# A change to a kernel

A Trainium2 kernel in raw Bass. Each change is traced through the code before it is run; then its result is given, and at the end why.

## The inputs

From the reference program:

~~~python
kernel_name = 'mk_perceiver_d2_seqx_r4_086a09'
~~~

The reference program's inputs, by name, type and shape:

~~~text
x: float32 [4, 256, 256]
ctx_1024: float32 [4, 4096, 256]
_lenS2: int32 [4]
L0_xattn_ln_gamma: float32 [256]
L0_xattn_ln_beta: float32 [256]
L0_xattn_w_q: float32 [256, 1024]
L0_xattn_w_kv: float32 [256, 2048]
L0_xattn_w_out: float32 [1024, 256]
L0_xattn_b_out: float32 [256]
L0_xattn_gate: float32 [1]
L0_attn_w_qkv: float32 [256, 768]
L0_attn_b_qkv: float32 [768]
L0_attn_w_out: float32 [256, 256]
L0_attn_b_out: float32 [256]
L0_ffn_w1s: float32 [256, 1024]
L0_ffn_w2s: float32 [256, 1024]
L0_ffn_w3s: float32 [1024, 256]
L0_ffn_W1: float32 [8, 256, 1024]
L0_ffn_W2: float32 [8, 256, 1024]
L0_ffn_W3: float32 [8, 1024, 256]
L0_ffn_Wg: float32 [256, 8]
L1_xattn_Wq: float32 [256, 256]
L1_xattn_Wk: float32 [256, 256]
L1_xattn_Wv: float32 [256, 256]
L1_xattn_Wo: float32 [256, 256]
L1_attn_W_qkv: float32 [256, 768]
L1_attn_W_proj: float32 [256, 256]
L1_attn_b_proj: float32 [256]
L1_attn_lambda_q1: float32 [8]
L1_attn_lambda_k1: float32 [8]
L1_attn_lambda_q2: float32 [8]
L1_attn_lambda_k2: float32 [8]
L1_attn_subln_w: float32 [16]
L1_ffn_gate_w: float32 [32, 256]
L1_ffn_e_bias: float32 [32]
L1_ffn_up_w: float32 [32, 128, 256]
L1_ffn_down_w: float32 [32, 256, 128]
L1_ffn_shared_up_w: float32 [512, 256]
L1_ffn_shared_down_w: float32 [256, 512]
~~~

## The kernel

This version passes the check below. Parts that the changes do not touch are left out, as marked.

~~~python
from contextlib import ExitStack
import numpy as np
import concourse.bass as bass
from concourse import mybir
F32 = mybir.dt.float32
F32R = mybir.dt.float32r
I32 = mybir.dt.int32
ALU = mybir.AluOpType
ACT = mybir.ActivationFunctionType
AX = mybir.AxisListType
P = 128
B = 4
SQ = 256
SK = 4096
D = 256
KD = D // P
TOK = B * SQ
NT = TOK // P
EPS = 1e-5
class Scope:
    def __init__(self, nc, stack, prefix, start=0):
        self.nc, self.stack, self.prefix, self.start = nc, stack, prefix, start
    def sb(self, name, shape, dt=F32):
        return self.stack.enter_context(self.nc.sbuf_tensor(f"{self.prefix}_{name}", shape, dt))
    def ps(self, name, shape, dt=F32):
        return self.stack.enter_context(self.nc.psum_tensor(f"{self.prefix}_{name}", shape, dt))
    def sem(self, name, ahead=0):
        handle = self.nc.alloc_semaphore(name=f"{self.prefix}_{name}")
        if self.start + ahead:
            self.nc.gpsimd.sem_inc(handle, self.start + ahead)
        return handle
def normalize_and_transpose(nc, name, x, xT, ident, affine=None, twice=False, rows=None):
# ... lines 33 to 51 left out
        block = stack.enter_context(nc.Block())
# ... lines 53 to 55 left out
            def _(sp):
                sp.dma_start(gb[:, 0, :], affine[0].partition_broadcast(P)).then_inc(affine_in, 16)
                sp.dma_start(gb[:, 1, :], affine[1].partition_broadcast(P)).then_inc(affine_in, 16)
# ... lines 59 to 91 left out
        def _(pe):
            for t in range(NT):
                pe.wait_ge(xn_ready, t + 1)
                if t >= 2:
                    pe.wait_ge(evacuated, t - 1)
                for k in range(KD):
                    ins = pe.transpose(pt[t % 2][:, k * P:(k + 1) * P], xn[:, t, k * P:(k + 1) * P], ident[:, :])
                ins.then_inc(transposed, 1)
        @block.scalar
        def _(act):
            for n in range(norms):
                act.wait_ge(inv_ready, n + 1)
                act.activation(rstd[:, :], inv[:, :], ACT.Sqrt).then_inc(root_ready, 1)
            for t in range(NT):
                act.wait_ge(transposed, t + 1)
                act.activation(xT[:, :, t * P:(t + 1) * P], pt[t % 2][:, 0:D].rearrange("p (k n) -> p k n", k=KD),
                               ACT.Copy).then_inc(evacuated, 1)
# ... lines 109 to 118 left out
        w_in = s.sem("w_in")
        q_done = s.sem("q_done")
        q_scaled = s.sem("q_scaled")
        high_ready = s.sem("high_ready")
        low_ready = s.sem("low_ready")
        high_out = [s.sem(f"high_out{i}") for i in range(2)]
        low_out = [s.sem(f"low_out{i}") for i in range(2)]
        block = stack.enter_context(nc.Block())
# ... lines 127 to 140 left out
        def _(pe):
            pe.wait_ge(w_in, 16)
            for n, (m, h) in enumerate(units):
                if n >= 2:
                    pe.wait_ge(q_scaled, n - 1)
                for k in range(KD):
                    ins = pe.matmul(pq[n % 2][:, :], wq[:, k, m * P:(m + 1) * P], xT[:, k, h * 512:(h + 1) * 512],
                                    start=(k == 0), stop=(k == KD - 1))
                ins.then_inc(q_done, 1)
# ... lines 150 to 161 left out
        def _(dve):
            for n in range(len(units)):
                dve.wait_ge(high_ready, n + 1)
                if n >= 2:
                    dve.wait_ge(low_out[n % 2], 16 * (n // 2))
                dve.tensor_tensor(low[n % 2][:, :], qs[n % 2][:, :], high[n % 2][:, :].bitcast(F32),
                                  ALU.subtract).then_inc(low_ready, 1)
PAIRS = 8
CH = SK // P
CG = SK // 512
UN = CH // 2
RING = 4
def wide_attention(nc, ctxT, w_kv, q_high, q_low, ctx_split, w_split, o_out, ident, ones):
# ... lines 175 to 178 left out
    ST = CH // 2
    LAST = ST * G
    BANKS = 3
# ... lines 182 to 185 left out
        land = [s.sb(f"land{i}", [P, KD, 512]) for i in range(2)]
# ... lines 187 to 191 left out
        keys = [[s.sb(f"keys{i}{h}", [P, SK], F32R) for h in range(2)] for i in range(2)]
# ... lines 193 to 201 left out
        mx = s.sb("mx", [P, 2, 2, CG])
        mrow = s.sb("mrow", [P, 4])
# ... lines 204 to 208 left out
        ps_s = [s.ps(f"ps_s{i}", [P, 512]) for i in range(BANKS)]
        ps_m = s.ps("ps_m", [P, 2, 512])
# ... lines 211 to 215 left out
        high_ready, low_ready = s.sem("high_ready"), s.sem("low_ready")
# ... lines 217 to 221 left out
        w_high, w_low = s.sem("w_high"), s.sem("w_low")
# ... lines 223 to 225 left out
        vproj_done, v_ready = s.sem("vproj_done"), s.sem("v_ready")
        init_done, s_ready, exp_done, pv_done, summed = (s.sem(n) for n in ("init_done", "s_ready", "exp_done", "pv_done", "summed"))
        m_done, m_taken, m_link, neg_ready = (s.sem(n) for n in ("m_done", "m_taken", "m_link", "neg_ready"))
# ... lines 229 to 231 left out
        block = stack.enter_context(nc.Block())
# ... lines 233 to 573 left out
            def take_values(q, hb):
                dve.wait_ge(vproj_done, 2 * CG * q + hb + 1)
                if q:
                    dve.wait_ge(pv_done, (2 * q - 1) * ST + hb + 1)
                dve.tensor_copy(values[:, 2 * hb:2 * hb + 2, :], ps_v[:, :].rearrange("p (c n) -> p c n", c=2)).then_inc(v_ready, 1)
# ... lines 579 to 679 left out
def project_out(nc, name, oT, inner, w, x, bias=None, gate=None):
    blocks = inner // P
    in_dram = len(oT.shape) == 2
    with nc.cleanup_on_exit(), ExitStack() as stack:
# ... lines 684 to 691 left out
        w_in = s.sem("w_in")
# ... lines 693 to 697 left out
        added = s.sem("added")
        block = stack.enter_context(nc.Block())
# ... lines 700 to 723 left out
            def _(act):
                act.wait_ge(row_in, 32)
                act.activation(tanh_sb[:, :], gate_sb[:, :], ACT.Tanh).then_inc(tanh_ready, 1)
        @block.vector
        def _(dve):
# ... lines 729 to 733 left out
            for t in range(NT):
                dve.wait_ge(product, t + 1)
                if t >= 2:
                    dve.wait_ge(added, t - 1)
# ... lines 738 to 743 left out
                dve.scalar_tensor_tensor(x[:, t, :], y[t % 2][:, :], scale, x[:, t, :],
                                         ALU.mult, ALU.add).then_inc(added, 1)
def narrow_attention(nc, ctx_split, w_k, w_v, lens, q_high, q_low, k_rows, edges, o_out, ident, consts):
    DH = 16
    W = 2 * DH
    HEAD = 64
    KEYS = 4
    ROWS = KEYS + 3 * DH
    ST = CH // 2
    VW = DH + 1
# ... lines 754 to 760 stand in the diff
    with nc.cleanup_on_exit(), ExitStack() as stack:
        s = Scope(nc, stack, "na", 1)
        w_land = s.sb("w_land", [P, 2, KD, D])
        w_high = s.sb("w_high", [P, 2, KD, D], F32R)
        w_low = s.sb("w_low", [P, 2, KD, D], F32R)
# ... lines 766 to 769 left out
        keys = [s.sb(f"keys{i}", [P, SK], F32R) for i in range(2)]
        v_all = [s.sb(f"v_all{i}", [P, CH, H, VW]) for i in range(2)]
        probs = s.sb("probs", [P, RP, 2 * SQ])
        q = [s.sb(f"q{i}", [P, SQ], F32R) for i in range(3)]
        key_index = s.sb("key_index", [P, 512])
        offsets = s.sb("offsets", [P, CG])
        ends = s.sb("ends", [P, B, CG])
# ... lines 777 to 790 stand in the diff
        edge_index, edge_sb = spare[:, 0:SK], spare[:, SK:2 * SK].bitcast(F32R)
        w_in, const_in, edge_in = s.sem("w_in"), s.sem("const_in"), s.sem("edge_in")
        sel_in = s.sem("sel_in")
# ... lines 794 to 798 left out
        kp_done, masked, hi_ready, lo_ready = (s.sem(n) for n in ("kp_done", "masked", "hi_ready", "lo_ready"))
        hi_stored = [s.sem(f"hi_stored{m}") for m in range(2)]
        lo_stored = [s.sem(f"lo_stored{m}") for m in range(2)]
        vp_done, v_ready = s.sem("vp_done"), s.sem("v_ready")
        keys_in = [[s.sem(f"keys_in{i}{half}") for half in range(2)] for i in range(2)]
        q_in = [s.sem(f"q_in{i}") for i in range(3)]
        s_ready, exp_done, pv_done = s.sem("s_ready"), s.sem("exp_done"), s.sem("pv_done")
        m_done, m_taken, m_link, msplit_ready = (s.sem(n) for n in ("m_done", "m_taken", "m_link", "msplit_ready"))
        mT_done, q_ready = s.sem("mT_done"), s.sem("q_ready")
        ov_ready, summed, rden_ready, o_ready = (s.sem(n) for n in ("ov_ready", "summed", "rden_ready", "o_ready"))
# ... lines 809 to 815 stand in the diff
            return a + CG if a + CG < N else None
        def buffer(n, value):
            return n % 4 if n < (CG if value else FIRST) else 2 + n % 2 if value else n % 2
        loads, count = {}, [0] * 4
        for value, first, last in ((False, 0, N), (True, CG, N)):
            for n in range(first, last):
                count[buffer(n, value)] += 1
# ... lines 823 to 828 stand in the diff
                i = buffer(n, value)
                if value and n == CG:
                    sp.wait_ge(kp_done, 1 + 2 * FIRST)
                elif value:
                    sp.wait_ge(vp_done, 1 + 2 * (n - 1))
                elif n >= FIRST:
                    sp.wait_ge(kp_done, 1 + 2 * (n - 1))
# ... lines 836 to 839 left out
            def store_keys(n, m):
                b, k = divmod(n, CG)
                cols = slice(k * 512, (k + 1) * 512)
                rows = 2 * b * D + m * P
                sp.wait_ge(hi_ready, 1 + 2 * n + m + 1)
                sp.dma_start(k_rows[rows:rows + P, cols], k_high[m][:, :].bitcast(F32)).then_inc(hi_stored[m], 16)
                sp.wait_ge(lo_ready, 1 + 2 * n + m + 1)
                sp.dma_start(k_rows[rows + D:rows + D + P, cols], k_low[m][:, :].bitcast(F32)).then_inc(lo_stored[m], 16)
            def load_keys(a, half):
                b, i = divmod(a, PAIRS)
                m = i // 4
                cols = slice(half * HK, (half + 1) * HK)
# ... lines 852 to 923 left out
                    store_keys(k_block(a), 1)
            store_out(G - 1)
            for i in range(2):
# ... lines 927 to 943 stand in the diff
                    pe.wait_ge(ctx_in[i], 1 + 16 * loads[True, n])
                for j in range(2):
                    cols = slice((2 * half + j) * P, (2 * half + j + 1) * P)
                    x = 0
                    for c in range(KD):
                        for of, w in ((0, w_high), (0, w_low), (1, w_high)):
                            ins = pe.matmul(bank[:, j * D:(j + 1) * D], ctx[i][:, of, c, cols], w[:, 1, c, :],
# ... lines 951 to 953 left out
            def maximum(a, u):
                k, half = divmod(u, 2)
                if u == 0:
                    pe.wait_ge(q_in[a % 3], 1 + 96 * (a // 3 + 1))
# ... lines 958 to 987 stand in the diff
            def weigh(a, u):
# ... lines 989 to 995 stand in the diff
                        r = W * (2 * (c % 2) + h)
                        ins = pe.matmul(ps_o[r:r + VW, a % 2, :], v_all[b % 2][:, c, 2 * i + h, :],
                                        probs[:, (a * CH + c) % RP, h * SQ:(h + 1) * SQ],
                                        start=(c < 2), stop=(c >= CH - 2), tile_position=(0, r))
                ins.then_inc(pv_done, 1)
            def add_up(a):
                pe.wait_ge(ov_ready, 1 + a + 1)
                pe.matmul(ps_p[0:W, 0:SQ], sel_num[:, :], ov[:, :], start=True, stop=True)
                pe.matmul(ps_p[0:W, SQ:2 * SQ], sel_den[:, :], ov[:, :], start=True, stop=True).then_inc(summed, 1)
# ... lines 1005 to 1009 left out
            for n in range(FIRST):
                for m in range(2):
# ... lines 1012 to 1019 stand in the diff
            for u in range(2 * (FIRST - 5), ST):
                maximum(0, u)
            turn_maximum(0)
            pe.wait_ge(masked, 1 + 2 * FIRST)
# ... lines 1024 to 1057 stand in the diff
        def _(act):
            def take_high(n, m):
                act.wait_ge(masked, 1 + 2 * n + m + 1)
                act.wait_ge(hi_stored[m], 1 + 16 * n)
                act.activation(k_high[m][:, :], k_masked[m][:, :], ACT.Copy).then_inc(hi_ready, 1)
            def take_values(n, half, bank):
                b, k = divmod(n, CG)
# ... lines 1065 to 1070 left out
                act.activation(v_all[b % 2][:, c:c + 2, :, 0:DH], bank[:, :].rearrange("p (c h d) -> p c h d", c=2, h=H),
                               ACT.Copy).then_inc(v_ready, 1)
            def exponents(a, t, h):
                c = a * CH + 2 * t
                act.wait_ge(s_ready, 1 + c + h + 1)
# ... lines 1076 to 1109 stand in the diff
                dve.tensor_copy(w_high[:, j, :, :], w_land[:, j, :, :]).then_inc(high_split, 1)
            def mask_keys(n, m, bank):
                b, k = divmod(n, CG)
                dve.wait_ge(kp_done, 1 + 2 * n + m + 1)
                dve.wait_ge(hi_ready, 1 + max(2 * (n - 1) + m + 1, 0))
                dve.wait_ge(lo_ready, 1 + max(2 * (n - 1) + m + 1, 0))
                dve.scalar_tensor_tensor(k_masked[m][:, :], key_index[:, :], ends[:, b, k:k + 1], bank[:, :],
                                         ALU.is_lt, ALU.mult).then_inc(masked, 1)
            def mark_edges(b):
                if b:
                    dve.wait_ge(edge_stored, 1 + 16 * b)
                dve.tensor_scalar(edge_sb, edge_index, edge_ends[0:4, b:b + 1], edge_rows[0:4, 2:3], ALU.is_ge, ALU.mult
# ... lines 1122 to 1134 stand in the diff
                dve.wait_ge(m_link, 1 + 2 * a + 2)
                dve.scalar_tensor_tensor(msplit[:, :, 1], mrow[:, :], -1.0, msplit[:, :, 0].bitcast(F32),
                                         ALU.mult, ALU.subtract).then_inc(msplit_ready, 1)
            def copy_out(a):
                dve.wait_ge(pv_done, 1 + (a + 1) * CG)
                dve.wait_ge(summed, 1 + a)
                dve.tensor_copy(ov[:, :], ps_o[:, a % 2, :]).then_inc(ov_ready, 1)
            def divide(a):
                dve.wait_ge(summed, 1 + a + 1)
                dve.reciprocal(rden[:, :], ps_p[0:W, SQ:2 * SQ]).then_inc(rden_ready, 1)
                dve.wait_ge(rden_ready, 1 + a + 1)
                dve.wait_ge(o_stored[a % 2], 1 + 16 * (a // 2))
                dve.tensor_tensor(o_sb[a % 2][:, :], ps_p[0:W, 0:SQ], rden[:, :], ALU.mult).then_inc(o_ready, 1)
            dve.memset(ps_o[:, :, :], 0.0).then_inc(fixed, 1)
            dve.wait_ge(w_in, 1 + 32)
# ... lines 1150 to 1172 left out
            for a in range(G):
                kb = k_block(a)
                for t in range(ST):
                    if t == 2 and a:
                        copy_out(a - 1)
                    if a + 1 < G:
                        for u in units(t):
# ... lines 1180 to 1188 stand in the diff
            copy_out(G - 1)
            divide(G - 1)
        @block.gpsimd
        def _(pool):
            def take_low(n, m):
                pool.wait_ge(hi_ready, 1 + 2 * n + m + 1)
                pool.wait_ge(lo_stored[m], 1 + 16 * n)
                pool.tensor_tensor(k_low[m][:, :], k_masked[m][:, :], k_high[m][:, :].bitcast(F32), ALU.subtract
                                   ).then_inc(lo_ready, 1)
            def clear_shift(a):
                if a >= 3:
                    pool.wait_ge(s_ready, 1 + (a - 2) * CH)
                    pool.wait_ge(lo_ready, 1 + 2 * min(a - 2 + FIRST, N))
                for h in range(2):
                    pool.memset(q[a % 3][h * HEAD:h * HEAD + 2, :].bitcast(F32), 0.0).then_inc(q_zero, 1)
# ... lines 1204 to 1232 left out
        block = stack.enter_context(nc.Block())
        @block.tensor
        def _(pe):
            for t in range(NT):
                if t >= 2:
                    pe.wait_ge(evacuated, t - 1)
                for k in range(KD):
                    ins = pe.transpose(pt[t % 2][:, k * P:(k + 1) * P], rows[:, t, k * P:(k + 1) * P], ident[:, :])
                ins.then_inc(transposed, 1)
        @block.scalar
        def _(act):
            for t in range(NT):
                act.wait_ge(transposed, t + 1)
                act.activation(rowsT[:, :, t * P:(t + 1) * P], pt[t % 2][:, 0:D].rearrange("p (k n) -> p k n", k=KD),
                               ACT.Copy).then_inc(evacuated, 1)
def self_attention(nc, name, xT, w, o_rows, ident, consts, bias=None, v_bias=None, v_rows=None, minus_lam=None):
    DV = 16
# ... lines 1250 to 1252 left out
    TPS = R // 32
# ... lines 1254 to 1256 left out
    RP, RW = 8, 3
# ... lines 1258 to 1275 left out
        mx = [s.sb(f"mx{i}", [P, 4, 2]) for i in range(2)]
        msplit = [s.sb(f"msplit{i}", [P, 2, TPS, P], F32R) for i in range(2)]
# ... lines 1278 to 1280 left out
        second = [s.sb(f"second{i}", [P, 2, 4, DV]) for i in range(2)]
        ps_m = [s.ps(f"ps_m{i}", [P, 2, 512]) for i in range(2)]
        ps_two = [s.ps(f"ps_two{i}", [P, 2, 512]) for i in range(2)]
        ps_s = [ps_two[0][:, i, :] for i in range(2)]
        ps_q, ps_o = ps_two[1][:, 0, :], ps_two[1][:, 1, :]
        turned = ps_q[:, 0:SQ].rearrange("p (a i d) -> p a i d", a=2, i=4)
        w_in, const_in, bias_in = s.sem("w_in"), s.sem("const_in"), s.sem("bias_in")
        fixed, zeroed = s.sem("fixed"), s.sem("zeroed")
        v_done, v_ready, v_stored = s.sem("v_done"), s.sem("v_ready"), s.sem("v_stored")
        v_in = [s.sem(f"v_in{b}") for b in range(B)]
        c_done, high_ready, low_ready = s.sem("c_done"), s.sem("high_ready"), s.sem("low_ready")
        e_done, first_taken, second_taken = s.sem("e_done"), s.sem("first_taken"), s.sem("second_taken")
        m_done, m_taken, m_link, msplit_ready = (s.sem(n) for n in ("m_done", "m_taken", "m_link", "msplit_ready"))
        t_done, q_ready, wide_ready = s.sem("t_done"), s.sem("q_ready"), s.sem("wide_ready")
        s_done, exp_done, w_done, ov_ready = (s.sem(n) for n in ("s_done", "exp_done", "w_done", "ov_ready"))
        a_done, r_link, taken, second_ready, joined = (s.sem(n) for n in ("a_done", "r_link", "taken", "second_ready", "joined"))
        block = stack.enter_context(nc.Block())
# ... lines 1298 to 1346 left out
            def project_values(t):
                if t >= 2:
                    pe.wait_ge(v_ready, t - 1)
                for k in range(KD):
                    ins = pe.matmul((ps_o if t % 2 else ps_q)[:, 0:D], xT[:, k, t * P:(t + 1) * P], w_sb[:, k, 2 * D:3 * D],
                                    start=(k == 0), stop=(k == KD - 1))
                ins.then_inc(v_done, 1)
# ... lines 1354 to 1516 left out
            def take_values(t):
                dve.wait_ge(v_done, t + 1)
                bank = (ps_o if t % 2 else ps_q)[:, 0:D]
                if diff:
                    dve.tensor_copy(v_all[:, t // 2, t % 2, :, 0:DV], bank.rearrange("p (h d) -> p h d", d=DV)).then_inc(v_ready, 1)
                else:
                    dve.tensor_tensor(v_row[:, t, :], bank, v_bias_sb[:, :], ALU.add).then_inc(v_ready, 1)
            def take_low(n):
                dve.wait_ge(high_ready, n + 1)
                if bias is None:
                    dve.tensor_tensor(low[:, n, :], ps_s[n % 2][:, :], high[:, n, :].bitcast(F32), ALU.subtract).then_inc(low_ready, 1)
                else:
                    dve.scalar_tensor_tensor(low[:, n, :], ps_s[n % 2][:, :], bias_cols[:, n % 4:n % 4 + 1],
                                             high[:, n, :].bitcast(F32), ALU.add, ALU.subtract).then_inc(low_ready, 1)
# ... lines 1531 to 1657 left out
        block = stack.enter_context(nc.Block())
        q1, k1, q2, k2 = vectors
        @block.sync
        def _(sp):
            for a, pair in enumerate(((q1, q2), (k1, k2))):
                for m, vec in enumerate(pair):
                    sp.dma_start(v[:, a, m, :], vec.partition_broadcast(P)).then_inc(loaded, 16)
        @block.scalar
        def _(act):
            act.wait_ge(step, 2)
            act.activation(exps[:, :], dots[:, :], ACT.Exp).then_inc(exp_ready, 1)
# ... lines 1669 to 1678 left out
def head_rms(nc, rows, weight):
    DV = 16
# ... lines 1681 to 1691 left out
        w_in, limited, squared, inv_ready, root_ready, step = (
            s.sem(n) for n in ("w_in", "limited", "squared", "inv_ready", "root_ready",
                                                                         "step"))
        block = stack.enter_context(nc.Block())
# ... lines 1696 to 1698 left out
        def _(sp):
            sp.dma_start(w[:, :], weight.partition_broadcast(P)).then_inc(w_in, 16)
        @block.scalar
        def _(act):
            act.wait_ge(limited, 1)
            act.activation(sq[:, :], small[:, :], ACT.Square, scale=DOWN).then_inc(squared, 1)
            act.wait_ge(inv_ready, 1)
            act.activation(root[:, :], inv[:, :], ACT.Sqrt).then_inc(root_ready, 1)
# ... lines 1707 to 1729 left out
def route(nc, name, xT, w_gate, weights, rev_index, bias=None):
    N = w_gate.shape[1]
# ... lines 1732 to 1747 left out
        w_in, product, sig_ready, step = s.sem("w_in"), s.sem("product"), s.sem("sig_ready"), s.sem("step")
        block = stack.enter_context(nc.Block())
        @block.sync
        def _(sp):
            sp.dma_start(w_sb[:, :, :], w_gate.rearrange("(k p) n -> p k n", p=P)).then_inc(w_in, 16)
            sp.dma_start(rev[:, :], rev_index[0:N].partition_broadcast(P)).then_inc(w_in, 16)
            if bias is not None:
                sp.dma_start(bias_sb[:, :], bias.partition_broadcast(P)).then_inc(w_in, 16)
        loads = 32 if bias is None else 48
        @block.tensor
        def _(pe):
            pe.wait_ge(w_in, loads)
            for t in range(NT):
                for k in range(KD):
                    ins = pe.matmul(ps_l[:, t, :], xT[:, k, t * P:(t + 1) * P], w_sb[:, k, :],
                                    start=(k == 0), stop=(k == KD - 1))
            ins.then_inc(product, 1)
        if bias is not None:
            @block.scalar
            def _(act):
                act.wait_ge(product, 1)
                act.activation(scores[:, :, :], ps_l[:, :, :], ACT.Sigmoid).then_inc(sig_ready, 1)
# ... lines 1770 to 1821 left out
def gated_experts(nc, xT, xn, w_gate, order, below, w1, w2, w3, w12_rows, w3_rows, x_slots, y_slots, x, ident, ones):
# ... lines 1823 to 1826 left out
    TH = TOK // 512
    HALF = IB // 2
    WIDE = HALF * P
    W12, W3 = 2 * KD * INTER, IB * D
    PIECES = 2 * KD + 2
    RH = 4
    LAG = 2
    XR = 4
    with nc.cleanup_on_exit(), ExitStack() as stack:
# ... lines 1836 to 1840 left out
        block_of, earlier = order_sb[:, 16:32], order_sb[:, 32:96].rearrange("p (a b) -> p a b", a=NE)
# ... lines 1842 to 1852 left out
        land = [[land_all[:, (2 * h + j) * KD * WIDE:(2 * h + j + 1) * KD * WIDE].rearrange("p (k n) -> p k n", k=KD) for j in range(2)]
                + [land_all[:, W12 + h * HALF * D:W12 + (h + 1) * HALF * D].rearrange("p (m n) -> p m n", m=HALF)] for h in range(2)]
# ... lines 1855 to 1860 left out
        x_high, x_low = s.sb("x_high", [P, KD, TOK], F32R), s.sb("x_low", [P, KD, TOK], F32R)
        gate = [s.sb(f"gate{i}", [P, 512]) for i in range(2)]
        hidden = [s.sb(f"hidden{i}", [P, 512]) for i in range(RH)]
        h_high = [s.sb(f"h_high{i}", [P, 512], F32R) for i in range(RH)]
        h_low = [s.sb(f"h_low{i}", [P, 512], F32R) for i in range(RH)]
# ... lines 1866 to 1871 left out
        ps_y = s.ps("ps_y", [P, NT, D])
# ... lines 1873 to 1880 left out
        w_in = [s.sem(f"w_in{i}") for i in range(2)]
        w_high = [s.sem(f"w_high{i}") for i in range(2)]
        w_low = [s.sem(f"w_low{i}") for i in range(2)]
        x_split = s.sem("x_split")
        p_done, gelu_done, h_ready, hh_ready, hl_ready = (s.sem(n) for n in ("p_done", "gelu_done", "h_ready", "hh_ready", "hl_ready"))
        y_done, added = s.sem("y_done"), s.sem("added")
# ... lines 1887 to 1894 left out
        block = stack.enter_context(nc.Block())
        units = [(ib, th) for ib in range(IB) for th in range(TH)]
        U = len(units)
# ... lines 1898 to 2091 left out
        def _(dve):
# ... lines 2093 to 2135 left out
            def take_low(n):
                dve.wait_ge(hh_ready, n + 1)
                if n >= RH:
                    dve.wait_ge(y_done, n - RH + 1)
                dve.tensor_tensor(h_low[n % RH][:, :], hidden[n % RH][:, :], h_high[n % RH][:, :].bitcast(F32),
                                  ALU.subtract).then_inc(hl_ready, 1)
            def add(th):
                dve.wait_ge(y_done, U - 1 + th)
                for i in range(4):
                    t = 4 * th + i
                    dve.tensor_tensor(x[:, t, :], ps_y[:, t, :], x[:, t, :], ALU.add).then_inc(added, 1)
# ... lines 2147 to 2180 left out
        def _(pool):
            def split_weights(half, i):
                pool.wait_ge(w_high[half], i + 1)
                pool.tensor_tensor(piece(low, half, i), piece(land, half, i), piece(high, half, i).bitcast(F32),
                                   ALU.subtract).then_inc(w_low[half], 1)
# ... lines 2186 to 2198 left out
            for t in range(NT):
                pool.indirect_dma_start(routed[:, t, :], None, y_slots, bass.IndirectOffsetOnAxis(ap=pos[:, t:t + 1], axis=0)
                                        ).then_inc(gathered[t], 16)
# ... lines 2202 to 2285 stand in the diff
        x = s.sb("x", [P, NT, D])
        ident = s.sb("ident", [P, P])
        ones = s.sb("ones", [P, P])
        loaded, stored = s.sem("loaded"), s.sem("stored")
        def scratch(name, rows, cols):
            return nc.dram_tensor(name, [rows, cols], F32).ap()
        q_high0, q_low0, oT0 = scratch("q_high0", 1024, TOK), scratch("q_low0", 1024, TOK), scratch("oT0", B * 1024, SQ)
# ... lines 2293 to 2302 left out
            def _(sp):
                sp.dma_start(x[:, :, :], x_rows).then_inc(loaded, 16)
                sp.dma_start(ident[:, :], a["ident"]).then_inc(loaded, 16)
                sp.dma_start(ones[:, :], a["ones"]).then_inc(loaded, 16)
                sp.wait_ge(loaded, 48)
        def queries(name, w, inner, scale, high, low, affine=None):
            with ExitStack() as inner_stack:
                xT = Scope(nc, inner_stack, name).sb("xT", [P, KD, TOK])
                normalize_and_transpose(nc, name + "_norm", x, xT, ident, affine, affine is not None)
                project_queries(nc, name + "_proj", w, xT, inner, scale, high, low)
        def attend_self(name, w_qkv, consts, w_out, b_out, bias=None, v_bias=None, v_rows=None, lambdas=None, subln_w=None):
            with ExitStack() as inner_stack:
                inner = Scope(nc, inner_stack, name)
                xT = inner.sb("xT", [P, KD, TOK])
# ... lines 2317 to 2333 left out
        with ExitStack() as inner_stack:
            inner = Scope(nc, inner_stack, "f0")
            xT = inner.sb("xT", [P, KD, TOK])
# ... lines 2337 to 2347 left out
        with ExitStack() as inner_stack:
            inner = Scope(nc, inner_stack, "f1")
            xT = inner.sb("xT", [P, KD, TOK])
            weights = inner.sb("weights", [P, a["up_all"].shape[0], NT])
# ... lines 2352 to 2356 left out
            def _(sp):
                sp.dma_start(out_rows, x[:, :, :]).then_inc(stored, 16)
                sp.wait_ge(stored, 16)
# ... lines 2360 to 2428 left out
~~~

## The check

Each version is built for the chip and then run in the instruction-level simulator with its race detector on. The run must end, and the outputs must be finite and agree with the reference within bounds. A version can fail by a data race, a semaphore race, a deadlock, NaN or inf, wrong values, a read of memory that it has not written, or a refusal by the build. The simulator fills memory that was never written with NaN and refuses most reads of bytes that still belong to an earlier tile.

## Change 1, to the kernel above

~~~diff
--- before.py
+++ after.py
@@ -754,7 +754,7 @@
     H = 2 * PAIRS
     G = B * PAIRS
     N = B * CG
-    RP, RS, RM = 12, 3, 3
+    RP = 12
     AHEAD = 3
     FIRST = CG + AHEAD
     HK = SK // 2
@@ -777,14 +777,14 @@
         lens_i, lens_f = s.sb("lens_i", [P, B], I32), s.sb("lens_f", [P, B])
         edge_rows, edge_ends = s.sb("edge_rows", [P, 3]), s.sb("edge_ends", [P, B])
         sel_num, sel_den = s.sb("sel_num", [P, W]), s.sb("sel_den", [P, W])
-        mx = s.sb("mx", [P, 4, CG])
+        mx = s.sb("mx", [P, 2, 2, CG])
         mrow = s.sb("mrow", [P, 4])
         msplit = s.sb("msplit", [P, 4, 2], F32R)
         ov = s.sb("ov", [P, SQ])
         rden = s.sb("rden", [W, SQ])
         o_sb = [s.sb(f"o_sb{i}", [W, SQ]) for i in range(2)]
-        ps_s = [s.ps(f"ps_s{i}", [P, 512]) for i in range(RS)]
-        ps_m = [s.ps(f"ps_m{i}", [P, 512]) for i in range(RM)]
+        ps_s = [s.ps(f"ps_s{i}", [P, 512]) for i in range(2)]
+        ps_m = [s.ps(f"ps_m{i}", [P, 2, 512]) for i in range(2)]
         ps_p = s.ps("ps_p", [P, 512])
         ps_o = s.ps("ps_o", [P, 2, SQ])
         spare = v_all[1][0:4, :, :, :].rearrange("p c h d -> p (c h d)")
@@ -809,7 +809,7 @@
         o_stored = [s.sem(f"o_stored{i}") for i in range(2)]
         block = stack.enter_context(nc.Block())
         def units(t):
-            return (2 * t, 2 * t + 1) if t < 2 else (t + 2,) if t + 2 < ST else ()
+            return (0,) if t == 0 else (2 * t - 1, 2 * t) if t < 3 else (t + 2,) if t + 2 < ST else ()
         def k_block(a):
             return a + FIRST if a + FIRST < N else None
         def v_block(a):
@@ -823,6 +823,8 @@
                 loads[value, n] = count[buffer(n, value)]
         for n in range(CG):
             loads[True, n] = loads[False, n]
+        def first_bank(n, half):
+            return ps_m[1][:, 0, :] if half == 0 and n < 4 else ps_p
         @block.sync
         def _(sp):
             def load_ctx(n, value):
@@ -927,17 +929,16 @@
                 sp.wait_ge(o_stored[i], 1 + 16 * (G // 2))
         @block.tensor
         def _(pe):
-            def project_keys(n, m, bank):
+            def project_keys(n, m, bank, parts=range(KD)):
                 i = buffer(n, False)
-                if m == 0:
+                if m == 0 and 0 in parts:
                     pe.wait_ge(ctx_in[i], 1 + 16 * loads[False, n])
-                x = 0
-                for c in range(KD):
-                    for w, of in ((w_high, 0), (w_high, 1), (w_low, 0)):
+                for c in parts:
+                    for x, (w, of) in enumerate(((w_high, 0), (w_high, 1), (w_low, 0))):
                         ins = pe.matmul(bank[:, :], w[:, 0, c, m * P:(m + 1) * P], ctx[i][:, of, c, :],
-                                        start=(x == 0), stop=(x == 3 * KD - 1))
-                        x += 1
-                ins.then_inc(kp_done, 1)
+                                        start=(c == 0 and x == 0), stop=(c == KD - 1 and x == 2))
+                if KD - 1 in parts:
+                    ins.then_inc(kp_done, 1)
             def project_values(n, half, bank):
                 i = buffer(n, True)
                 if half == 0:
@@ -958,30 +959,31 @@
                     pe.wait_ge(q_zero, 1 + 2 * (a + 1))
                 if u in (0, ST // 2):
                     pe.wait_ge(keys_in[a % 2][2 * u // ST], 1 + 128 * (a // 2 + 1))
+                n = a * ST + u
+                if u == 1:
+                    pe.wait_ge(q_ready, 1 + 2 * a)
+                pe.wait_ge(m_taken, 1 + max(n - 1, 0))
                 for h in range(2):
-                    n = a * CH + 2 * u + h
-                    if u == 1 and h == 0:
-                        pe.wait_ge(q_ready, 1 + 2 * a)
-                    pe.wait_ge(m_taken, 1 + max(n + 1 - RM, 0))
                     r = slice(h * HEAD, h * HEAD + ROWS)
-                    pe.matmul(ps_m[n % RM][:, :], q[a % 3][r, half * P:(half + 1) * P], keys[a % 2][r, k * 512:(k + 1) * 512],
-                              start=True, stop=True).then_inc(m_done, 1)
+                    ins = pe.matmul(ps_m[n % 2][:, h, :], q[a % 3][r, half * P:(half + 1) * P], keys[a % 2][r, k * 512:(k + 1) * 512],
+                                    start=True, stop=True)
+                ins.then_inc(m_done, 1)
             def turn_maximum(a):
                 pe.wait_ge(msplit_ready, 1 + a + 1)
-                for j in range(4):
-                    h, half = divmod(j, 2)
-                    ins = pe.matmul(ps_m[((a + 1) * CH + 2) % RM][h * HEAD:h * HEAD + 2, half * P:(half + 1) * P],
-                                    msplit[:, j, :].bitcast(F32), ident[:, :], start=True, stop=True)
+                for half in range(2):
+                    for h in range(2):
+                        ins = pe.matmul(ps_m[1][h * HEAD:h * HEAD + 2, 0, half * P:(half + 1) * P],
+                                        msplit[:, 2 * half + h, :].bitcast(F32), ident[:, :], start=True, stop=True)
                 ins.then_inc(mT_done, 1)
             def scores(a, t):
                 n = a * CH + 2 * t
                 if t == 0:
                     pe.wait_ge(q_ready, 1 + 2 * (a + 1))
-                pe.wait_ge(exp_done, 1 + max(n + 2 - RS, 0))
+                pe.wait_ge(exp_done, 1 + n)
                 for i in range(2):
                     for h in range(2):
                         r = slice(h * HEAD, h * HEAD + ROWS)
-                        ins = pe.matmul(ps_s[(n + h) % RS][:, i * SQ:(i + 1) * SQ], keys[a % 2][r, (2 * t + i) * P:(2 * t + i + 1) * P],
+                        ins = pe.matmul(ps_s[h][:, i * SQ:(i + 1) * SQ], keys[a % 2][r, (2 * t + i) * P:(2 * t + i + 1) * P],
                                         q[a % 3][r, :], start=True, stop=True)
                         if i:
                             ins.then_inc(s_ready, 1)
@@ -989,7 +991,7 @@
                 b, i = divmod(a, PAIRS)
                 pe.wait_ge(exp_done, 1 + a * CH + 4 * u + 4)
                 if u == 0:
-                    pe.wait_ge(ov_ready, 1 + max(a - 1, 0))
+                    pe.wait_ge(ov_ready, 1 + a)
                     pe.wait_ge(v_ready, 1 + 2 * CG * (b + 1))
                 for c in range(4 * u, 4 * u + 4):
                     for h in range(2):
@@ -1012,8 +1014,8 @@
                     pe.wait_ge(masked, 1 + max(2 * (n - 1) + m + 1, 0))
                     project_keys(n, m, ps_s[m])
                 for half in range(2 if n < CG else 0):
-                    pe.wait_ge(v_ready, 1 + max(2 * (n - 1) + half + 1, 0))
-                    project_values(n, half, ps_p if half else ps_s[2])
+                    pe.wait_ge(v_ready, 1 + (2 * n + half if n >= 4 else max(2 * n + half - 1, 0)))
+                    project_values(n, half, first_bank(n, half))
                 if n >= 5:
                     maximum(0, 2 * (n - 5))
                     maximum(0, 2 * (n - 5) + 1)
@@ -1024,34 +1026,35 @@
             pe.wait_ge(v_ready, 1 + 2 * CG)
             for a in range(G):
                 kb, vb = k_block(a), v_block(a)
+                old = v_block(a - 1) if a else None
                 for t in range(ST):
                     scores(a, t)
                     if a + 1 < G:
                         for u in units(t):
                             maximum(a + 1, u)
-                    if t == 3 and a:
-                        pe.wait_ge(masked, 1 + 2 * min(a + FIRST, N))
-                        pe.wait_ge(v_ready, 1 + 2 * min(a + CG, N))
-                        add_up(a - 1)
                     if t == 1 and a:
                         weigh(a - 1, CG - 1)
                     elif t % 2 and t > 1:
                         weigh(a, t // 2 - 1)
-                    if t == 7 and kb is not None:
+                    if t == 0 and old is not None:
+                        pe.wait_ge(v_ready, 1 + 2 * old + 1)
+                        project_values(old, 1, ps_p)
+                    if t == 4 and a:
+                        pe.wait_ge(masked, 1 + 2 * min(a + FIRST, N))
+                        pe.wait_ge(v_ready, 1 + 2 * min(a + CG, N))
+                        add_up(a - 1)
+                    if t in (6, 8) and kb is not None:
                         pe.wait_ge(o_ready, 1 + a)
-                        project_keys(kb, 0, ps_p)
-                    if t == 10 and kb is not None:
+                        project_keys(kb, 0, ps_p, (t // 2 - 3,))
+                    if t in (10, 12) and kb is not None:
                         pe.wait_ge(masked, 1 + 2 * kb + 1)
-                        project_keys(kb, 1, ps_p)
-                    if t == 13 and vb is not None:
+                        project_keys(kb, 1, ps_p, (t // 2 - 5,))
+                    if t == 14 and vb is not None:
                         pe.wait_ge(o_ready, 1 + a)
                         pe.wait_ge(masked, 1 + 2 * min(a + FIRST + 1, N))
                         project_values(vb, 0, ps_p)
                 if a + 1 < G:
                     turn_maximum(a + 1)
-                if vb is not None:
-                    pe.wait_ge(v_ready, 1 + 2 * vb + 1)
-                    project_values(vb, 1, ps_p)
             weigh(G - 1, CG - 1)
             add_up(G - 1)
         @block.scalar
@@ -1076,34 +1079,34 @@
                 if c >= RP:
                     act.wait_ge(pv_done, 1 + (c - RP) // 4 + 1)
                 act.activation(probs[:, c % RP:c % RP + 2, h * SQ:(h + 1) * SQ],
-                               ps_s[(c + h) % RS][:, :].rearrange("p (c n) -> p c n", c=2), ACT.Exp).then_inc(exp_done, 1)
+                               ps_s[h][:, :].rearrange("p (c n) -> p c n", c=2), ACT.Exp).then_inc(exp_done, 1)
             def take_maximum(a):
                 act.wait_ge(mT_done, 1 + a + 1)
                 for h in range(2):
-                    act.activation(q[a % 3][h * HEAD:h * HEAD + 2, :], ps_m[((a + 1) * CH + 2) % RM][h * HEAD:h * HEAD + 2, 0:SQ],
+                    act.activation(q[a % 3][h * HEAD:h * HEAD + 2, :], ps_m[1][h * HEAD:h * HEAD + 2, 0, 0:SQ],
                                    ACT.Copy).then_inc(q_ready, 1)
             act.wait_ge(ones_ready, 1 + 1)
             for n in range(FIRST):
                 take_high(n, 0)
                 take_high(n, 1)
                 for half in range(2 if n < CG else 0):
-                    take_values(n, half, ps_p if half else ps_s[2])
+                    take_values(n, half, first_bank(n, half))
             take_maximum(0)
             for a in range(G):
                 kb, vb = k_block(a), v_block(a)
                 for t in range(ST):
                     for h in range(2):
                         exponents(a, t, h)
-                    if t == 9 and kb is not None:
+                    if t == 1 and a and v_block(a - 1) is not None:
+                        take_values(v_block(a - 1), 1, ps_p)
+                    if t == 10 and kb is not None:
                         take_high(kb, 0)
-                    if t == 12 and kb is not None:
+                    if t == 14 and kb is not None:
                         take_high(kb, 1)
-                    if t == 14 and vb is not None:
+                    if t == 15 and vb is not None:
                         take_values(vb, 0, ps_p)
                 if a + 1 < G:
                     take_maximum(a + 1)
-                if vb is not None:
-                    take_values(vb, 1, ps_p)
         @block.vector
         def _(dve):
             def split_weights(j):
@@ -1122,13 +1125,12 @@
                                   ).then_inc(edge_ready, 1)
             def take_maximum(a, u):
                 k, half = divmod(u, 2)
-                for h in range(2):
-                    n = a * CH + 2 * u + h
-                    dve.wait_ge(m_done, 1 + n + 1)
-                    dve.tensor_reduce(mx[:, 2 * h + half, k:k + 1], ps_m[n % RM][:, :], AX.X, ALU.max).then_inc(m_taken, 1)
+                n = a * ST + u
+                dve.wait_ge(m_done, 1 + n + 1)
+                dve.tensor_reduce(mx[:, half, :, k], ps_m[n % 2][:, :, :], AX.X, ALU.max).then_inc(m_taken, 1)
             def finish_maximum(a):
-                dve.wait_ge(m_taken, 1 + (a + 1) * CH)
-                dve.tensor_reduce(mrow[:, :], mx[:, :, :], AX.X, ALU.max).then_inc(m_link, 1)
+                dve.wait_ge(m_taken, 1 + (a + 1) * ST)
+                dve.tensor_reduce(mrow[:, :], mx[:, :, :, :].rearrange("p a h k -> p (a h) k"), AX.X, ALU.max).then_inc(m_link, 1)
                 dve.wait_ge(m_link, 1 + 2 * a + 1)
                 dve.wait_ge(mT_done, 1 + a)
                 dve.tensor_scalar(msplit[:, :, 0], mrow[:, :], -1.0, None, ALU.mult).then_inc(m_link, 1)
@@ -1180,9 +1182,9 @@
                             take_maximum(a + 1, u)
                     if t == 4 and a:
                         divide(a - 1)
-                    if t == 8 and kb is not None:
+                    if t == 9 and kb is not None:
                         mask_keys(kb, 0, ps_p)
-                    if t == 11 and kb is not None:
+                    if t == 13 and kb is not None:
                         mask_keys(kb, 1, ps_p)
                 if a + 1 < G:
                     finish_maximum(a + 1)
@@ -2202,84 +2204,118 @@
 def squared_experts(nc, xT, up, down, weights, x):
     E = up.shape[0]
     TH = TOK // 512
+    U = E * TH
+    LAG = 2
+    WL, WR, RH = 3, 3, 4
     with nc.cleanup_on_exit(), ExitStack() as stack:
-        s = Scope(nc, stack, "se", 1)
-        up_sb = [s.sb(f"up_sb{i}", [P, KD, P]) for i in range(2)]
-        down_sb = [s.sb(f"down_sb{i}", [P, D]) for i in range(2)]
+        s = Scope(nc, stack, "se")
+        x_high, x_low = s.sb("x_high", [P, KD, TOK], F32R), s.sb("x_low", [P, KD, TOK], F32R)
+        land = [s.sb(f"land{i}", [P, 2 * D]) for i in range(WL)]
+        w_high = [s.sb(f"w_high{i}", [P, 2 * D], F32R) for i in range(WR)]
+        w_low = [s.sb(f"w_low{i}", [P, 2 * D], F32R) for i in range(WR)]
         relu = [s.sb(f"relu{i}", [P, 512]) for i in range(2)]
-        hT = [s.sb(f"hT{i}", [P, 512]) for i in range(2)]
-        weight = s.sb("weight", [P, NT])
-        ps_u = [s.ps(f"ps_u{i}", [P, 512]) for i in range(2)]
+        hidden = [s.sb(f"hidden{i}", [P, 512]) for i in range(2)]
+        h_high = [s.sb(f"h_high{i}", [P, 512], F32R) for i in range(RH)]
+        h_low = [s.sb(f"h_low{i}", [P, 512], F32R) for i in range(RH)]
+        ps_u = [s.ps(f"ps_u{i}", [P, 512]) for i in range(3)]
         ps_y = [s.ps(f"ps_y{i}", [P, 4, D]) for i in range(2)]
-        w_in = [s.sem(f"w_in{i}") for i in range(2)]
-        u_done, relu_done, h_ready, y_done, weight_ready, added = (s.sem(n) for n in (
-            "u_done", "relu_done", "h_ready", "y_done", "weight_ready", "added"))
+        w_in = [s.sem(f"w_in{i}") for i in range(WL)]
+        x_split, high_ready, low_ready = s.sem("x_split"), s.sem("high_ready"), s.sem("low_ready")
+        u_done, relu_done, square_done, hh_ready, hl_ready, y_done, added = (s.sem(n) for n in (
+            "u_done", "relu_done", "square_done", "hh_ready", "hl_ready", "y_done", "added"))
         block = stack.enter_context(nc.Block())
-        U = 2 * TH
         @block.sync
         def _(sp):
-            def load(e, i):
-                sp.dma_start(up_sb[i][:, :, :], up[bass.ds(e * 2 + i, 1), :, :].rearrange("o (k p) n -> p (o k) n", p=P)
-                             ).then_inc(w_in[i], 16)
-                sp.dma_start(down_sb[i][:, :], down[bass.ds(e * 2 + i, 1), :, :].rearrange("o p n -> p (o n)")
-                             ).then_inc(w_in[i], 16)
-            load(0, 0)
-            load(0, 1)
-            with sp.Fori(1, E // 2) as e:
-                sp.wait_ge(y_done, 1 + e * U - U // 2)
-                load(e, 0)
-                sp.wait_ge(y_done, 1 + e * U)
-                load(e, 1)
+            for e in range(E):
+                if e >= WL:
+                    sp.wait_ge(high_ready, e - WL + 1)
+                    sp.wait_ge(low_ready, e - WL + 1)
+                sp.dma_start(land[e % WL][:, 0:D].rearrange("p (k n) -> p k n", k=KD), up[e].rearrange("(k p) n -> p k n", p=P)
+                             ).then_inc(w_in[e % WL], 16)
+                sp.dma_start(land[e % WL][:, D:2 * D], down[e]).then_inc(w_in[e % WL], 16)
         @block.tensor
         def _(pe):
-            def second(e, n):
-                pe.wait_ge(h_ready, 1 + e * U + (n + 1))
-                pe.wait_ge(added, 1 + e * (4 * U) + (4 * n - 4 if n >= 2 else 0))
+            def first(n):
+                e, th = n // TH, n % TH
+                cols = slice(th * 512, (th + 1) * 512)
+                if n == 0:
+                    pe.wait_ge(x_split, 2)
+                if th == 0:
+                    pe.wait_ge(high_ready, e + 1)
+                    pe.wait_ge(low_ready, e + 1)
+                if n >= 3:
+                    pe.wait_ge(relu_done, n - 2)
+                for k in range(KD):
+                    for j, (a, b) in enumerate(((w_high, x_high), (w_high, x_low), (w_low, x_high))):
+                        ins = pe.matmul(ps_u[n % 3][:, :], a[e % WR][:, k * P:(k + 1) * P], b[:, k, cols],
+                                        start=(k == 0 and j == 0), stop=(k == KD - 1 and j == 2))
+                ins.then_inc(u_done, 1)
+            def second(n):
+                e = n // TH
+                pe.wait_ge(hh_ready, n + 1)
+                pe.wait_ge(hl_ready, n + 1)
+                if n >= 2:
+                    pe.wait_ge(added, 4 * (n - 1))
                 for i in range(4):
-                    ins = pe.matmul(ps_y[n % 2][:, i, :], hT[n % 2][:, i * P:(i + 1) * P], down_sb[n // 2][:, :],
-                                    start=True, stop=True)
+                    for j, (a, b) in enumerate(((h_high, w_high), (h_high, w_low), (h_low, w_high))):
+                        ins = pe.matmul(ps_y[n % 2][:, i, :], a[n % RH][:, i * P:(i + 1) * P], b[e % WR][:, D:2 * D],
+                                        start=(j == 0), stop=(j == 2))
                 ins.then_inc(y_done, 1)
-            with pe.Fori(0, E // 2) as e:
-                for n in range(U):
-                    if n % 2 == 0:
-                        pe.wait_ge(w_in[n // 2], 1 + e * 32 + 32)
-                    pe.wait_ge(h_ready, 1 + e * U + (n - 1 if n >= 2 else 0))
-                    for k in range(KD):
-                        ins = pe.matmul(ps_u[n % 2][:, :], up_sb[n // 2][:, k, :], xT[:, k, (n % 2) * 512:(n % 2 + 1) * 512],
-                                        start=(k == 0), stop=(k == KD - 1))
-                    ins.then_inc(u_done, 1)
-                    if n:
-                        second(e, n - 1)
-                second(e, U - 1)
+            for n in range(U + LAG):
+                if n < U:
+                    first(n)
+                if n >= LAG:
+                    second(n - LAG)
         @block.scalar
         def _(act):
-            with act.Fori(0, E // 2) as e:
-                for n in range(U):
-                    act.wait_ge(u_done, 1 + e * U + (n + 1))
-                    act.wait_ge(h_ready, 1 + e * U + (n - 1 if n >= 2 else 0))
-                    act.activation(relu[n % 2][:, :], ps_u[n % 2][:, :], ACT.Relu).then_inc(relu_done, 1)
+            act.activation(x_high[:, :, :], xT[:, :, :], ACT.Copy).then_inc(x_split, 1)
+            for n in range(U):
+                act.wait_ge(u_done, n + 1)
+                if n >= 2:
+                    act.wait_ge(square_done, n - 1)
+                act.activation(relu[n % 2][:, :], ps_u[n % 3][:, :], ACT.Relu).then_inc(relu_done, 1)
+                act.wait_ge(relu_done, n + 1)
+                if n >= 2:
+                    act.wait_ge(hl_ready, n - 1)
+                act.activation(hidden[n % 2][:, :], relu[n % 2][:, :], ACT.Square).then_inc(square_done, 1)
+                act.wait_ge(square_done, n + 1)
+                if n >= RH:
+                    act.wait_ge(y_done, n - RH + 1)
+                act.activation(h_high[n % RH][:, :], hidden[n % 2][:, :], ACT.Copy).then_inc(hh_ready, 1)
         @block.vector
         def _(dve):
-            def add(e, n):
-                if n % 2 == 0:
-                    dve.wait_ge(added, 1 + e * (4 * U) + 4 * n)
-                    dve.tensor_copy(weight[:, :], weights[:, bass.ds(e * 2 + n // 2, 1), :].rearrange("p o t -> p (o t)")
-                                    ).then_inc(weight_ready, 1)
-                    dve.wait_ge(weight_ready, 1 + e * 2 + (n // 2 + 1))
-                dve.wait_ge(y_done, 1 + e * U + (n + 1))
+            def take_low(n):
+                dve.wait_ge(hh_ready, n + 1)
+                if n >= RH:
+                    dve.wait_ge(y_done, n - RH + 1)
+                dve.tensor_tensor(h_low[n % RH][:, :], hidden[n % 2][:, :], h_high[n % RH][:, :].bitcast(F32), ALU.subtract
+                                  ).then_inc(hl_ready, 1)
+            def add(n):
+                e, th = n // TH, n % TH
+                dve.wait_ge(y_done, n + 1)
+                if n >= 2:
+                    dve.wait_ge(added, 4 * (n - 1))
                 for i in range(4):
-                    t = 4 * (n % 2) + i
-                    dve.scalar_tensor_tensor(x[:, t, :], ps_y[n % 2][:, i, :], weight[:, t:t + 1], x[:, t, :],
+                    t = 4 * th + i
+                    dve.scalar_tensor_tensor(x[:, t, :], ps_y[n % 2][:, i, :], weights[:, e, t:t + 1], x[:, t, :],
                                              ALU.mult, ALU.add).then_inc(added, 1)
-            with dve.Fori(0, E // 2) as e:
-                for n in range(U):
-                    dve.wait_ge(relu_done, 1 + e * U + (n + 1))
-                    dve.wait_ge(y_done, 1 + e * U + (n - 1 if n >= 2 else 0))
-                    dve.scalar_tensor_tensor(hT[n % 2][:, :], ps_u[n % 2][:, :], 0.0, relu[n % 2][:, :],
-                                             ALU.max, ALU.mult).then_inc(h_ready, 1)
-                    if n:
-                        add(e, n - 1)
-                add(e, U - 1)
+            dve.wait_ge(x_split, 1)
+            dve.tensor_tensor(x_low[:, :, :], xT[:, :, :], x_high[:, :, :].bitcast(F32), ALU.subtract).then_inc(x_split, 1)
+            for n in range(U + LAG):
+                if n < U:
+                    take_low(n)
+                if n >= LAG:
+                    add(n - LAG)
+        @block.gpsimd
+        def _(pool):
+            for e in range(E):
+                pool.wait_ge(w_in[e % WL], 32 * (e // WL + 1))
+                if e >= WR:
+                    pool.wait_ge(y_done, TH * (e - WR + 1))
+                pool.tensor_copy(w_high[e % WR][:, :], land[e % WL][:, :]).then_inc(high_ready, 1)
+                pool.wait_ge(high_ready, e + 1)
+                pool.tensor_tensor(w_low[e % WR][:, :], land[e % WL][:, :], w_high[e % WR][:, :].bitcast(F32), ALU.subtract
+                                   ).then_inc(low_ready, 1)
 def perceiver(nc, a):
     with nc.cleanup_on_exit(), ExitStack() as stack:
         s = Scope(nc, stack, "g")
~~~

### Trace

1. Hunks in order.
 - `RS`, `RM` dropped.
 - `mx` becomes `[P, 2, 2, CG]`; `ps_s` is 2 banks; `ps_m` is 2 tensors of 2 banks.
 - `units` is rescheduled.
 - `first_bank` is new.
 - `project_keys` gains `parts`.
 - `maximum` does both heads per unit with one `m_done`; `turn_maximum` uses `ps_m[1]`.
 - `scores` waits on all earlier exponents; `weigh` waits on `ov_ready` 1 + a.
 - The prologue value banks change, and so do the steps of the `ps_p` users in the main loop (PE, ACT, DVE).
 - `take_maximum` and `finish_maximum` count `ST` per head pair.
 - `squared_experts` is rewritten unrolled, with high/low F32R operands, GpSimd splitting weights, and semaphores starting at 0.

2. PSUM space. Narrow: ps_s 2 + ps_m 4 + ps_p 1 + ps_o 1 = 8 banks, exactly full. Squared: ps_u 3 + two ps_y of [4, 256] fp32 (2 banks each) = 7. Both fit.

3. `units`: t=0 gives 0; t=1 gives 1, 2; t=2 gives 3, 4; t=3 gives 5; t=13 gives 15; t=14 and 15 give none. All 16 units appear once, in order. With n = a*16+u, `pe.wait_ge(m_taken, 1 + max(n - 1, 0))` means unit n-2 has been reduced, and that is the last unit to use `ps_m[n % 2]`. Heads h=0 and h=1 are different row tiles but write different banks `[:, h, :]`, so the Trainium skill's PSUM rule about row tiles is respected.

4. Is the index order of the maxima kept? `mx[:, half, :, k]` takes [P, 2] from a [P, 2, 512] reduce. `"p a h k -> p (a h) k"` gives index 2*half+h, and `turn_maximum` reads `msplit[:, 2 * half + h, :]` into row h*64, columns half*128. The indexing agrees. `finish_maximum` waits `(a + 1) * ST`, matching one increment per unit, and its own `m_link` wait precedes the next write of `mx`.

5. `ps_m[1]` bank 0 serves the turn. The last unit of each pair is odd and is reduced before `msplit_ready`. Afterwards unit 0 goes to `ps_m[0]`; unit 1 waits `q_ready` 1+2a, meaning the previous pair's two ACT reads are complete. No collision.

6. Prologue values. For n<4, half 0 uses `ps_m[1][:, 0, :]` and half 1 uses `ps_p`. At n=2, half 0 waits 3 takes (indices 0..2, index 2 being the previous user); half 1 waits 4 (index 3). At n=4, half 0 waits 8 and half 1 waits 9, each exactly the preceding take. `maximum(0, 1)` first writes `ps_m[1]` at n=5, after the n=4 wait of 8 takes, so no half-0 take is outstanding. ACT uses the same `first_bank`.

7. Scores. n = a*32+2t; `exp_done` 1+n means both banks have been read. ACT reads `ps_s[h]` after `s_ready` c+h+1, and PE increments for h=0, then h=1, at i=1. Both sides match. In the prologue `ps_s[m]` holds keys, and PE waits masked 22 before the first score.

8. `ps_p` in a middle iteration, a=5: old = 12, kb = 16, vb = 13.
 - t=0: `v_ready` 1+25 means half 0 of block 12 is taken; half 1 is projected. ACT takes it after its t=1 exponents.
 - t=4: `add_up(4)` waits masked 32 and `v_ready` 1+26, the latter met by that take.
 - DVE t=4 divides, giving `o_ready` 5, which PE t=6 waits for.
 - t=6, 8 give c=0, 1 of m=0. The start flag is only on c=0 x=0; nothing else writes that bank between. DVE masks at t=9.
 - t=10 waits masked 33; c=0, 1 at t=10, 12; DVE masks at t=13.
 - t=14 waits masked 34; ACT takes half 0 at t=15.
 Every handover of the bank has a wait.

9. Can these waits cycle? At t=10 PE needs the t=9 mask, which stands behind unit 11, issued at PE t=9. At t=12 unit 14 needs unit 12 taken, behind that mask only. At t=14 the mask of t=13 stands behind unit 15, issued at t=13. ACT `take_high` at 10 and 14 needs masks already reachable. No cycle among these engines. `weigh(a, 0)` at t=3 needs `copy_out(a-1)`; DVE runs it at t=2 after units 0..2, and its `pv_done` comes from PE t=1. That resolves, and also keeps DVE's read of the shared `ps_o` bank away from PE writes.

10. Batch edge a=8: `weigh(8, 0)` needs 32 `v_ready`. Block 15 half 1 is projected at t=0 and taken at t=1. Satisfied. At the tail, a=24 has old=31; for a≥25 old is None. Coverage is complete.

11. SP load order. Value block n waits vp_done 1+2*(n-1), i.e. blocks up to n-2. That half now lands at t=0 of the next iteration, after `maximum(a + 1, 0)` has waited for keys and q. A cycle would need SP to queue that value load ahead of those loads; the SP loop body is left out, so this stays open. Other left-out lines could also hold an `m_done` count or `RM`; none is printed.

12. Squared experts, weights. SP fills `land[e % 3]` with two 16s; GpSimd waits 32*(e//3+1). At e=3 SP waits high and low counts 1, so the first 32 are consumed before more are posted: no semaphore mixing. `w_high[0]` is rewritten at e=3 after `y_done` TH*1 = 2, both halves of expert 0. PE reaching `first(6)` has already issued `second(3)`, so it resolves. GpSimd touches only SBUF; its F32R `tensor_copy` is an ordinary SBUF memory op, and `pool.tensor_tensor` into F32R is printed elsewhere.

13. Squared experts, activations. `first(n)` waits `relu_done` n-2, freeing `ps_u[n % 3]`. `hidden[n % 2]` is rewritten after `hl_ready` n-1, and that low needed `hh_ready` n-1, so both readers are finished. `h_high[n % 4]` and `h_low` wait `y_done` n-3, i.e. second(n-4). `ps_y[n % 2]` waits `added` 4(n-1). x rows: add(n) waits 4(n-1), finishing add(n-2), the same th since TH=2. With LAG 2, step n needs only second(n-4) and add(n-4): no cycle. Relu times max(u, 0) became Square of Relu, the same value. `weights[:, e, t:t+1]` is a [P, 1] scalar from the declared [P, E, NT].

14. New buffers: x pair 16 KiB, land and weights 18 KiB, relu and hidden 8 KiB, h pairs 16 KiB, 58 KiB in all, modest beside 208 KiB. `x_split` goes 1 (ACT), then 2 (DVE), with DVE waiting 1 and PE 2.

15. Forecast: no printed fault. The riskiest access is `project_values(old, 1, ps_p)` across the iteration boundary, closed by `pe.wait_ge(v_ready, 1 + 2 * old + 1)` and by the `add_up` wait on `v_ready`. The residue is the unseen SP order, a possible deadlock.

Verdict before the run: it passes the check (chance of passing: 80 in 100).

### Result

The version passed the check. It also gave the right result on a Trainium2 chip.

## Why change 1 passed

A near version failed with a data race:

~~~text
PsumBankConflict: PSUM bank conflict (core 0): PE WRITE(na_ps_o) and the earlier DVE READ(na_ps_o) both use PSUM bank 7, partitions 0-31, and nothing orders them: the earlier instruction is DVE instruction #2742 and engine PE is only synchronized with DVE instructions through #2741.
Prior Instruction I-53006 : DVE TensorCopy wait:S[na_summed]>=31 out=[dt.float32@na_ov_set:[[256, 128], [1, 256]]] in=[dt.float32@na_ps_o_set:[[512, 128], [1, 256]]]  update:S[na_ov_ready]++1
[cut]
~~~

From that version to this one:

~~~diff
--- before.py
+++ after.py
@@ -992,5 +992,5 @@
                 pe.wait_ge(exp_done, 1 + a * CH + 4 * u + 4)
                 if u == 0:
-                    pe.wait_ge(ov_ready, 1 + max(a - 1, 0))
+                    pe.wait_ge(ov_ready, 1 + a)
                     pe.wait_ge(v_ready, 1 + 2 * CG * (b + 1))
                 for c in range(4 * u, 4 * u + 4):
~~~

The fragile place is the PSUM tensor `ps_o`. Its two halves, `ps_o[:, a % 2, :]`, share one bank: 2 × 256 fp32 is 2 KiB. The code writes one half in `weigh(a, 0)`, and `copy_out(a - 1)` reads the other. The PSUM page sets the rule: TensorE and VectorE must be kept apart by bank × quadrant, not by address.

Before the change, `add_up(a - 1)` at t == 3 stood ahead of `weigh(a, 0)` on PE. Its `pe.wait_ge(ov_ready, 1 + a + 1)`, with a - 1 put in, gave 1 + a. The change moves `add_up` to t == 4, after that `weigh`. Its new `pe.wait_ge(ov_ready, 1 + a)` restores the order.

The near version kept `1 + max(a - 1, 0)`, which frees the half but not the bank. Its message shows a DVE copy waiting `S[na_summed]>=31`, which is `copy_out(30)`, against a PE write to bank 7; likely that is `weigh(31, 0)`. PE was synchronized only through the preceding DVE instruction. Earlier a were likely covered by accident: at t == 3 unit 5 waits for unit 3, which DVE takes after the copy. At a = 31 no maxima remain.

The trace in hindsight. The forecast was right, but the deciding place got one clause. Step 9 said `weigh(a, 0)` needs `copy_out(a-1)` and that this keeps DVE's read "of the shared `ps_o` bank away from PE writes". That is the real protection. The trace never noted that moving `add_up` behind `weigh` made the stronger wait necessary, and step 15 named a `ps_p` access as riskiest instead.

Step 13 is false in "step n needs only second(n-4) and add(n-4)": `first(n)` also waits `relu_done` n - 2, and `second(n - 2)` waits `hh_ready` and `hl_ready` n - 1. The conclusion of no cycle stands.

Step 11 rested on left-out SP lines; the pass settles that their order does not deadlock, and that no stale `RM` stopped the build.

To carry over. When a change moves a PE instruction that carried a wait past another PE write, check that the write still waits for readers of its whole PSUM bank, including in the last iteration, where other waits drop out.
